# A change to a kernel

A Trainium2 kernel in Tile for eight cores. Each change is traced through the code before it is run; then its result is given, and at the end why.

## The inputs

From the reference program:

~~~python
kernel_name = 'mk_hybrid_d1_jaxref_r8_e7793c'
~~~

The reference program's inputs, by name, type and shape, before any split over the cores:

~~~text
L0_attn_a_x: bfloat16 [16, 512, 128]
L0_attn_a_Wqk: bfloat16 [128, 256]
L0_attn_a_bqk: bfloat16 [256]
L0_attn_a_Wv: bfloat16 [128, 128]
L0_attn_a_bv: bfloat16 [128]
L0_attn_a_Wn: bfloat16 [128, 16]
L0_attn_a_bn: bfloat16 [16]
L0_attn_a_Wo: bfloat16 [128, 128]
L0_attn_a_bo: bfloat16 [128]
L0_attn_b_wq: bfloat16 [128, 128]
L0_attn_b_bq: bfloat16 [128]
L0_attn_b_wk: bfloat16 [128, 128]
L0_attn_b_bk: bfloat16 [128]
L0_attn_b_wv: bfloat16 [128, 128]
L0_attn_b_bv: bfloat16 [128]
L0_attn_b_wo: bfloat16 [128, 128]
L0_attn_b_bo: bfloat16 [128]
L0_ffn_router_w: bfloat16 [128, 16]
L0_ffn_gate_w: bfloat16 [16, 128, 128]
L0_ffn_up_w: bfloat16 [16, 128, 128]
L0_ffn_down_w: bfloat16 [16, 128, 128]
~~~

## The kernel

This version passes the check below.

~~~python
import numpy as np
import concourse.bass as bass
import concourse.tile as tile
from concourse import mybir
from concourse.libnrt import (
    PhysicalAddress,
    get_dma_mask_from_physical,
    logical_to_physical_core_id,
)
from concourse.kernels.custom_comms.operand import DstId, remote_transfer
F32 = mybir.dt.float32
F16 = mybir.dt.float16
BF = mybir.dt.bfloat16
U32 = mybir.dt.uint32
A = mybir.AluOpType
AF = mybir.ActivationFunctionType
AX = mybir.AxisListType
GROUPS = [list(range(8))]
EPS = 1e-5
CAP = 1280.0
HOLD = (0, 6)
NB, NT, D, E, H = 2, 4, 128, 16, 16
SCALE = float(1.0 / np.sqrt(np.float32(8.0)))
def input_shard_spec():
    return {"L0_attn_a_x": (("core_a", "core_b", "hbm"), None, None)}
def _consts():
    p = np.arange(128)
    c16, c32 = {}, {}
    c16["tri"] = (p[:, None] < p[None, :]).astype(np.float32)
    c16["ones"] = np.ones((128, 128), np.float32)
    c16["amask"] = ((p % 64)[:, None] <= np.arange(64)[None, :]).astype(np.float32)
    c16["bd"] = (p[:, None] // 8 == p[None, :] // 8).astype(np.float32)
    r = np.arange(96)
    c16["bm"] = ((p // 8)[:, None] == (r // 6)[None, :]).astype(np.float32)
    c16["bms"] = c16["bm"] / 16
    c16["sx"] = np.full((128, 1), 1 / 16, np.float32)
    c16["id"] = np.eye(128, dtype=np.float32)
    c32["id"] = np.eye(128, dtype=np.float32)
    c32["pm"] = np.stack([((p // 8) % 4 == j) for j in range(4)], 1).astype(np.float32)
    c32["it"] = (p[:, None] + 128 * np.arange(4)[None, :]).astype(np.float32)
    c32["i16"] = np.tile(np.arange(16, dtype=np.float32)[None], (128, 1))
    return c16, c32
def _pack(d, dtype):
    off, cur, parts = {}, 0, []
    for k, v in d.items():
        off[k] = (cur, v.shape[1])
        cur += v.shape[1]
        parts.append(v)
    return np.concatenate(parts, 1).astype(dtype), off
def kernel(tc, ins, outs):
    nc = tc.nc
    I = {k[3:]: v for k, v in ins.items()}
    out = outs[0]
    V, S, G, T = nc.vector, nc.scalar, nc.gpsimd, nc.tensor
    n16, o16 = _pack(_consts()[0], np.float16)
    n32, o32 = _pack(_consts()[1], np.float32)
    d16 = nc.inline_tensor(n16, name="cst16")
    d32 = nc.inline_tensor(n32, name="cst32")
    lt = nc.inline_tensor(((np.arange(128) // 16)[None, :] < np.arange(8)[:, None]).astype(np.float32) / 16, name="ltab")
    from contextlib import ExitStack, nullcontext
    with ExitStack() as es:
        cp = es.enter_context(tc.sbuf_pool(name="cp", bufs=1))
        wk = es.enter_context(tc.sbuf_pool(name="wk", bufs=2))
        ps = es.enter_context(tc.psum_pool(name="ps", bufs=1))
        dr = es.enter_context(tc.tile_pool(name="dr", bufs=1, space=bass.MemoryType.DRAM))
        def two(shape, dtype=F32, name="two"):
            return ps.tile(shape, dtype, name=name, tag="two", bufs=3)
        def one(shape, dtype=F32, name="one"):
            return ps.tile(shape, dtype, name=name, tag="one", bufs=2)
        X = [cp.tile([128, NT, D], F32, name=f"X{b}") for b in range(NB)]
        xb = [cp.tile([128, NT, D], BF, name=f"xb{b}") for b in range(NB)]
        for b in range(NB):
            nc.sync.dma_start(out=xb[b][:], in_=I["attn_a_x"][b].rearrange("(p c) d -> p c d", c=NT))
        c16 = cp.tile([128, n16.shape[1]], F16, name="c16")
        c32 = cp.tile([128, n32.shape[1]], F32, name="c32")
        nc.scalar.dma_start(out=c16[:], in_=d16[:, :])
        nc.scalar.dma_start(out=c32[:], in_=d32[:, :])
        def C16(k):
            o, n = o16[k]
            return c16[:, o:o + n]
        def C32(k):
            o, n = o32[k]
            return c32[:, o:o + n]
        def load(key, shape, src, eng):
            t = cp.tile(shape, BF, name="w_" + key)
            eng.dma_start(out=t[:], in_=src)
            return t
        Wqk = load("Wqk", [128, 256], I["attn_a_Wqk"][:, :], nc.scalar)
        Wn = load("Wn", [128, 16], I["attn_a_Wn"][:, :], nc.scalar)
        Wv = load("Wv", [128, 128], I["attn_a_Wv"][:, :], nc.scalar)
        rows = cp.tile([1, 784], BF, name="rows")
        ro, cur = {}, 0
        for k in ["attn_a_bqk", "attn_a_bn", "attn_b_bq", "attn_b_bk", "attn_b_bv", "attn_b_bo"]:
            ro[k] = (cur, I[k].shape[0])
            cur += I[k].shape[0]
        def row(k, lo=0, n=None):
            o, m = ro[k]
            return rows[:, o + lo:o + lo + (n or m)]
        def rowload(k):
            nc.sync.dma_start(out=row(k), in_=I[k][:].rearrange("(o n) -> o n", o=1))
        for k in ["attn_a_bqk", "attn_a_bn"]:
            rowload(k)
        bkv = cp.tile([128, 2, 128], BF, name="bkv")
        boa = cp.tile([128, 128], BF, name="boa")
        nc.sync.dma_start(out=bkv[:, 0, :], in_=I["attn_a_bqk"][128:256].partition_broadcast(128))
        nc.sync.dma_start(out=bkv[:, 1, :], in_=I["attn_a_bv"][:].partition_broadcast(128))
        nc.sync.dma_start(out=boa[:], in_=I["attn_a_bo"][:].partition_broadcast(128))
        Wo = load("Wo", [128, 128], I["attn_a_Wo"][:, :], nc.sync)
        wb4 = [load(k, [128, 128], I["attn_b_" + k][:, :], nc.sync) for k in ["wq", "wk", "wv", "wo"]]
        Rw = load("rw", [128, 16], I["ffn_router_w"][:, :], nc.sync)
        for k in ["attn_b_bq", "attn_b_bk", "attn_b_bv", "attn_b_bo"]:
            rowload(k)
        Wg = load("wg", [128, E, 128], I["ffn_gate_w"].rearrange("e d h -> d e h"), nc.sync)
        Wu = load("wu", [128, E, 128], I["ffn_up_w"].rearrange("e d h -> d e h"), nc.sync)
        Wd = load("wd", [128, E, 128], I["ffn_down_w"].rearrange("e d h -> d e h"), nc.sync)
        pid = nc.sync.partition_id()
        ltm = cp.tile([128, 1], F32, name="ltm")
        nc.sync.dma_start(out=ltm[:], in_=lt[bass.ds(pid, 1), :].rearrange("o p -> p o"))
        onesb = cp.tile([1, 128], BF, name="onesb")
        V.memset(onesb[:], 1.0)
        zz = cp.tile([128, 512], F16, name="zz")
        V.memset(zz[:], 0.0)
        def warm(n):
            zp = one([128, 512], name="zp")
            for _ in range(n):
                T.matmul(zp[:], lhsT=zz[:, 0:128], rhs=zz[:], start=True, stop=True)
        warm(16)
        mh = cp.tile([128, 4], F32, name="mh")
        V.memset(mh[:], -0.5)
        idb = cp.tile([128, 128], BF, name="idb")
        V.tensor_copy(out=idb[:], in_=C16("id"))
        Wnr = cp.tile([128, 16, 8], BF, name="Wnr")
        V.tensor_copy(out=Wnr[:], in_=Wn[:].unsqueeze(2).to_broadcast([128, 16, 8]))
        bnr = cp.tile([1, 16, 8], BF, name="bnr")
        V.tensor_copy(out=bnr[:], in_=row("attn_a_bn").unsqueeze(2).to_broadcast([1, 16, 8]))
        bc = cp.tile([128, 8], F32, name="bc")
        def bias_cols(lo, cols):
            p = one([128, 8], name="bcp")
            for i, c in enumerate(cols):
                T.matmul(p[:, i:i + 1], lhsT=c, rhs=onesb[:, 0:1], start=True, stop=True)
            V.tensor_copy(out=bc[:, lo:lo + len(cols)], in_=p[:, 0:len(cols)])
        WbT = cp.tile([128, 4, 128], BF, name="WbT")
        Rwc = cp.tile([128, 16], F32, name="Rwc")
        ltk = cp.tile([128, 128], F16, name="ltk")
        def early_setup():
            bias_cols(0, [row("attn_a_bqk", 0, 128), row("attn_a_bqk", 128, 128), bnr[:].rearrange("o a b -> o (a b)")])
            V.tensor_scalar(out=bc[:, 5:6], in0=bc[:, 2:3], scalar1=-1.0, scalar2=None, op0=A.mult)
        def late_setup():
            pm = one([128, 16], name="rwm")
            T.matmul(pm[:], lhsT=C16("ones"), rhs=Rw[:], start=True, stop=True)
            V.tensor_copy(out=Rwc[:], in_=Rw[:])
            V.scalar_tensor_tensor(out=Rwc[:], in0=pm[:], scalar=-1.0 / D, in1=Rwc[:], op0=A.mult, op1=A.add)
            bias_cols(3, [row("attn_b_bq"), row("attn_b_bk")])
            wtp = one([128, 4, 128], BF, name="wtp")
            for i in range(4):
                T.transpose(wtp[:, i, :], wb4[i][:], idb[:])
            S.copy(out=WbT[:], in_=wtp[:])
        vpad = []
        def pads():
            for b in range(NB):
                vpad.append([wk.tile([128, 2, NT, 128], F16, name=f"vpad{b}{q}", tag="h", bufs=18) for q in range(2)])
                for q in range(2):
                    G.memset(vpad[b][q][:].rearrange("p a b c -> p (a b c)"), 0.0)
        def bias(bank, r):
            T.matmul(bank, lhsT=onesb[:], rhs=r.unsqueeze(1).to_broadcast([1, NT, 128]), start=True, stop=False,
                     skip_group_check=True)
        def norm(b, nat=False, src=None):
            rs, nm = yield from norm1(b, src)
            return (yield from norm2(b, rs, nm, nat, src))
        pow_mark, xn_mark, sm_mark = {}, {}, {}
        def norm1(b, src=None):
            st = wk.tile([128, NT, 6], F32, name="st")
            mv = wk.tile([128, NT, 2], F32, name="mv")
            for i in range(NT):
                V.bn_stats(out=st[:, i, :], in_=(src or X[b])[:, i, :])
            for i in range(NT):
                V.bn_aggr(out=mv[:, i, :], in_=st[:, i, :])
            yield
            rs = wk.tile([128, NT], F32, name="rs")
            V.tensor_scalar(out=rs[:], in0=mv[:, :, 1], scalar1=EPS, scalar2=None, op0=A.add)
            pow_mark[b] = G.tensor_tensor(out=rs[:], in0=rs[:], in1=mh[:], op=A.pow)
            return rs, mv
        def norm2(b, rs, mv, nat=False, src=None):
            nm = wk.tile([128, NT], F32, name="nmr")
            with tc.issue_after(xn_mark[0].ins) if nat and b == 1 else nullcontext():
                V.scalar_tensor_tensor(out=nm[:], in0=mv[:, :, 0], scalar=-1.0, in1=rs[:], op0=A.mult, op1=A.mult)
            xn = wk.tile([128, NT, D], F16, name="xn")
            for i in range(NT):
                if i < 2:
                    S.activation(out=xn[:, i, :], in_=(src or X[b])[:, i, :], func=AF.Identity, scale=rs[:, i:i + 1],
                                 bias=nm[:, i:i + 1])
                else:
                    xn_mark[b] = V.tensor_scalar(out=xn[:, i, :], in0=(src or X[b])[:, i, :], scalar1=rs[:, i:i + 1],
                                                 scalar2=nm[:, i:i + 1], op0=A.mult, op1=A.add)
            yield
            tp = one([128, NT, D], F16, name="tp")
            for i in range(NT):
                T.transpose(tp[:, i, :], xn[:, i, :], C16("id"))
            xT = wk.tile([128, NT * D], F16, name="xT", bufs=4)
            if nat:
                S.copy(out=xT[:].rearrange("d (p i) -> d i p", i=NT), in_=tp[:])
            else:
                S.copy(out=xT[:], in_=tp[:].rearrange("p a b -> p (a b)"))
            return xT
        def attn_a(b):
            xT = yield from norm(b, True, xb[b])
            warm(2)
            pa = two([128, 2, 512], name="pa")
            T.matmul(pa[:, 0, :], lhsT=Wnr[:].rearrange("p a b -> p (a b)"), rhs=xT[:], start=True, stop=True)
            T.matmul(pa[:, 1, :], lhsT=Wqk[:, 0:128], rhs=xT[:], start=True, stop=True)
            en = wk.tile([128, 512], F32, name="en", tag="f32a")
            S.activation(out=en[:], in_=pa[:, 0, :], func=AF.Exp, scale=-1.0, bias=bc[:, 5:6])
            qT = wk.tile([128, 512], F16, name="qTa")
            V.scalar_tensor_tensor(out=qT[:], in0=pa[:, 1, :], scalar=bc[:, 0:1], in1=en[:], op0=A.add, op1=A.mult)
            yield
            pk = one([128, 512], name="pk")
            T.matmul(pk[:], lhsT=Wqk[:, 128:256], rhs=xT[:], start=True, stop=True)
            warm(3)
            kT = wk.tile([128, 512], F16, name="kTa")
            S.activation(out=kT[:], in_=pk[:], func=AF.Identity, bias=bc[:, 1:2])
            qTm = wk.tile([128, 4, 512], F16, name="qTm", tag="qTm")
            for j in range(4):
                V.tensor_scalar(out=qTm[:, j, :], in0=qT[:], scalar1=C32("pm")[:, j:j + 1], scalar2=None, op0=A.mult)
            yield
            sm = {}
            def scores(gp, cpi):
                sp = two([128, 2, 2, 4, 64], name="sp")
                for c in range(2):
                    ch = cpi * 2 + c
                    for sub in range(2):
                        t0 = ch * 128 + sub * 64
                        for gg in range(2):
                            g = gp * 2 + gg
                            T.matmul(sp[sub * 64:sub * 64 + 64, gg, c, :, :],
                                     lhsT=kT[32 * g:32 * g + 32, t0:t0 + 64],
                                     rhs=qTm[32 * g:32 * g + 32, :, t0:t0 + 64], start=True, stop=True)
                m = sm[gp, cpi] = wk.tile([128, 2, 2, 4, 64], F16, name="sm", tag="h", bufs=18)
                mask = C16("amask").unsqueeze(1).to_broadcast([128, 16, 64])
                if gp == 0:
                    S.copy(out=m[:], in_=sp[:])
                    mv = m[:].rearrange("p a b j t -> p (a b j) t")
                    sm_mark[b] = G.tensor_tensor(out=mv, in0=mv, in1=mask, op=A.mult)
                else:
                    V.tensor_tensor(out=m[:], in0=sp[:], in1=mask, op=A.mult)
            scores(0, 0)
            yield
            scores(0, 1)
            yield
            pkv = two([128, 2, NT, 128], name="pkv")
            for i in range(NT):
                xi = xT[:, i * 128:(i + 1) * 128]
                T.matmul(pkv[:, 0, i, :], lhsT=xi, rhs=Wqk[:, 128:256], start=True, stop=True)
                T.matmul(pkv[:, 1, i, :], lhsT=xi, rhs=Wv[:], start=True, stop=True)
            kv = wk.tile([128, 2, NT, 128], F16, name="kv", tag="kv")
            V.tensor_tensor(out=kv[:], in0=pkv[:], in1=bkv[:].unsqueeze(2).to_broadcast([128, 2, NT, 128]), op=A.add)
            vv = kv[:, 1].rearrange("p c (g j d) -> p c g j d", g=4, j=4)
            vp = vpad[b]
            for j in range(4):
                V.tensor_copy(out=vp[j // 2][:, j % 2].rearrange("p c (g j d) -> p c g j d", g=4, j=4)[:, :, :, j, :],
                              in_=vv[:, :, :, j, :])
            yield
            scores(1, 0)
            yield
            if b == 0:
                cx = [one([128, NT, 64], name="cx")[:] for _ in range(2)]
            else:
                t = two([128, 2, 512], name="cx")
                cx = [t[:, q, 0:256].rearrange("p (c t) -> p c t", c=NT) for q in range(2)]
            def ctx(gs, cs):
                for c in cs:
                    for g in gs:
                        for j in range(4):
                            for sub in range(2):
                                T.matmul(cx[sub][32 * g:32 * g + 32, c, :],
                                         lhsT=vp[j // 2][sub * 64:sub * 64 + 64, j % 2, c, 32 * g:32 * g + 32],
                                         rhs=sm[g // 2, c // 2][sub * 64:sub * 64 + 64, g % 2, c % 2, j, :],
                                         start=(g < 2 and c == 0 and j == 0), stop=False, skip_group_check=True)
            ctx((0, 1), (0, 1))
            yield
            stt = wk.tile([128, 8, 128], F16, name="stt")
            V.memset(stt[:, 0, :], 0.0)
            stp = two([128, 8, 128], name="stp")
            for n in range(1, 8):
                full, half = n // 2, n % 2
                items = [(i, 0, 128) for i in range(full)] + ([(full, 0, 64)] if half else [])
                for q, (i, lo, hi) in enumerate(items):
                    T.matmul(stp[:, n, :], lhsT=kv[lo:hi, 0, i, :], rhs=kv[lo:hi, 1, i, :],
                             start=(q == 0), stop=(q == len(items) - 1))
            V.tensor_tensor(out=stt[:, 1:8, :], in0=stp[:, 1:8, :], in1=C16("bd").unsqueeze(1).to_broadcast([128, 7, 128]),
                            op=A.mult)
            G.tensor_tensor(out=X[b][:], in0=xb[b][:], in1=boa[:].unsqueeze(1).to_broadcast([128, NT, D]), op=A.add)
            yield
            scores(1, 1)
            yield
            ctx((0, 1), (2, 3))
            yield
            for half in range(2):
                m = slice(64 * half, 64 * half + 64)
                for sub in range(2):
                    for c in range(NT):
                        T.matmul(cx[sub][m, c, :], lhsT=stt[:, c * 2 + sub, m],
                                 rhs=qT[:, c * 128 + sub * 64:c * 128 + sub * 64 + 64],
                                 start=(c == 0 and half == 1), stop=False, skip_group_check=True)
            yield
            ctx((2, 3), (0, 1))
            yield
            ctx((2, 3), (2, 3))
            yield
            cT = wk.tile([128, NT, 2, 64], F16, name="cT")
            for sub in range(2):
                if sub == 0:
                    S.copy(out=cT[:, :, sub, :], in_=cx[sub])
                else:
                    V.tensor_copy(out=cT[:, :, sub, :], in_=cx[sub])
            py = one([128, NT, D], name="py")
            for i in range(NT):
                T.matmul(py[:, i, :], lhsT=cT[:].rearrange("d c s t -> d (c s t)").rearrange("d (p i) -> d i p", i=NT)[:, i, :], rhs=Wo[:], start=True, stop=True)
            V.tensor_tensor(out=X[b][:], in0=X[b][:], in1=py[:], op=A.add)
        def route(f, b, oh, osum):
            tp = one([128, NT, D], name="tpx")
            for i in range(NT):
                T.transpose(tp[:, i, :], X[b][:, i, :], C32("id"))
            xT32 = wk.tile([128, NT * D], F32, name="xT32", tag="f32a")
            S.copy(out=xT32[:], in_=tp[:].rearrange("p a b -> p (a b)"))
            yield
            f.rs[b], f.nm[b] = yield from norm1(b)
            pl = one([128, NT, E], name="pl")
            for i in range(NT):
                T.matmul(pl[:, i, :], lhsT=xT32[:, i * 128:(i + 1) * 128], rhs=Rwc[:], start=True, stop=True)
            yield
            l = wk.tile([128, NT, E], F32, name="l")
            V.tensor_copy(out=l[:], in_=pl[:])
            m8 = wk.tile([128, NT, 8], F32, name="m8")
            ix = wk.tile([128, NT, 8], U32, name="ix")
            for i in range(NT):
                V.max(out=m8[:, i, :], in_=l[:, i, :])
            for i in range(NT):
                V.max_index(out=ix[:, i, :], in_max=m8[:, i, :], in_values=l[:, i, :])
            yield
            f.sel[b] = l, m8
            xf = wk.tile([128, NT, 2], F32, name="xf")
            V.tensor_copy(out=xf[:], in_=ix[:, :, 0:2])
            V.tensor_tensor(out=oh[:], in0=xf[:].unsqueeze(3).to_broadcast([128, NT, 2, E]),
                            in1=C32("i16").unsqueeze(1).unsqueeze(1).to_broadcast([128, NT, 2, E]), op=A.is_equal)
            with nc.allow_low_precision(reason="counts of at most 4 are exact"):
                V.tensor_reduce(out=osum, in_=oh.rearrange("p i k e -> p (k e) i"), op=A.add, axis=AX.X)
        def weigh(f, b):
            l, m8 = f.sel[b]
            rs = f.rs[b]
            xT = yield from norm2(b, rs, f.nm[b])
            ls = wk.tile([128, NT, E + 2], F32, name="ls")
            top = m8[:, :, 0:1]
            V.tensor_tensor(out=ls[:, :, 0:E], in0=l[:], in1=top.to_broadcast([128, NT, E]), op=A.subtract)
            V.tensor_tensor(out=ls[:, :, E:E + 2], in0=m8[:, :, 0:2], in1=top.to_broadcast([128, NT, 2]), op=A.subtract)
            yield
            V.tensor_tensor(out=ls[:], in0=ls[:], in1=rs[:].unsqueeze(2).to_broadcast([128, NT, E + 2]), op=A.mult)
            th = wk.tile([128, NT, E + 2], F32, name="th")
            S.activation(out=th[:], in_=ls[:], func=AF.Tanh, scale=0.5)
            V.tensor_scalar(out=ls[:], in0=th[:], scalar1=-1.0, scalar2=1.0, op0=A.mult, op1=A.add)
            V.reciprocal(out=ls[:], in_=ls[:])
            V.scalar_tensor_tensor(out=ls[:], in0=th[:], scalar=1.0, in1=ls[:], op0=A.add, op1=A.mult)
            yield
            sm = wk.tile([128, NT], F32, name="smx")
            V.tensor_reduce(out=sm[:], in_=ls[:, :, 0:E], op=A.add, axis=AX.X)
            V.reciprocal(out=sm[:], in_=sm[:])
            pk = wk.tile([128, NT, 2], F32, name="pkk")
            V.tensor_tensor(out=pk[:], in0=ls[:, :, E:E + 2], in1=sm[:].unsqueeze(2).to_broadcast([128, NT, 2]), op=A.mult)
            return xT, pk
        class Round:
            pass
        def routing(f, b):
            yield from route(f, b, f.oh[:, b], f.osum[:, b, :])
        def weights(f, b):
            f.xT[b], pk = yield from weigh(f, b)
            V.tensor_tensor(out=f.ohp[:, b * NT:(b + 1) * NT], in0=f.oh[:, b],
                            in1=pk[:].unsqueeze(3).to_broadcast([128, NT, 2, E]), op=A.mult)
        def new_round(rnd):
            f = Round()
            f.rnd = rnd
            f.oh = cp.tile([128, NB, NT, 2, E], F16, name=f"oh{rnd}")
            f.osum = cp.tile([128, NB, 32], F16, name=f"osum{rnd}")
            f.ohp = cp.tile([128, NB * NT, 2, E], F32, name=f"ohp{rnd}")
            f.xT, f.sel, f.rs, f.nm, f.h = [None] * NB, {}, {}, {}, {}
            return f
        def exchange(f, todo):
            rnd, ohs, osum, ohp = f.rnd, f.oh, f.osum, f.ohp
            pc = one([128, 32], name="pc")
            for b in range(NB):
                T.matmul(pc[:], lhsT=C16("ones"), rhs=osum[:, b, :], start=(b == 0), stop=(b == 1))
            mine = cp.tile([16, 32], F16, name=f"mine{rnd}")
            every = cp.tile([128, 32], F16, name=f"every{rnd}")
            V.tensor_copy(out=mine[:], in_=pc[0:16, :])
            with tc.collective(replica_groups=GROUPS, shared_outs=[every[:]], sems=1) as cc:
                (recv,) = cc.sems
                inc = cc.remote_dma_broadcast_einops(every[:], mine[:], remote_sem=recv, repeat="R p f -> S (R p) f")
                cc.wait_inc(recv, inc, acquire=[every[:]])
            together(*[weights(f, b) for b in todo])
            pr = one([128, NB, NT, 32], name="pr")
            prf = pr[:].rearrange("p b i e -> p (b i) e")
            for b in range(NB):
                oc = ohs[:, b].rearrange("p i k e -> p i (k e)")
                T.matmul(pr[:, b], lhsT=C16("tri"), rhs=osum[:, b:b + 1, :].to_broadcast([128, NT, 32]), start=(b == 0),
                         stop=False, skip_group_check=True)
                for j in range(NT - 1):
                    T.matmul(pr[:, b, j + 1:NT], lhsT=C16("id"), rhs=oc[:, j:j + 1, :].to_broadcast([128, NT - 1 - j, 32]),
                             start=False, stop=(b == 0 and j == 2), skip_group_check=True)
            T.matmul(pr[:, 1], lhsT=C16("ones"), rhs=osum[:, 0:1, :].to_broadcast([128, NT, 32]), start=False, stop=False,
                     skip_group_check=True)
            T.matmul(prf, lhsT=ltk[:], rhs=every[:].unsqueeze(1).to_broadcast([128, NB * NT, 32]), start=False, stop=True,
                     skip_group_check=True)
            kp = wk.tile([128, 2, E, NB * NT], F16, name="kp", bufs=1)
            V.scalar_tensor_tensor(out=kp[:].rearrange("p k e i -> p i k e"),
                                   in0=prf.rearrange("p i (k e) -> p i k e", k=2), scalar=CAP, in1=ohp[:], op0=A.is_lt,
                                   op1=A.mult)
            pw = one([128, 128], name="pw")
            for k in range(2):
                f.mark_pe = T.matmul(pw[:], lhsT=kp[:, k].rearrange("p e i -> p (e i)"), rhs=C16("id"), start=(k == 0),
                                   stop=(k == 1))
            wT = wk.tile([128, 128], F16, name="wT", bufs=1)
            f.mark_v = V.tensor_copy(out=wT[:], in_=pw[:])
            wdr = dr.tile([E, NB, 512], F16, name=f"wdr{rnd}")
            nc.sync.dma_start(out=wdr[:].rearrange("e b (i t) -> (e b i) t", i=NT), in_=wT[:])
            f.wb = [cp.tile([128, E, 512], F16, name=f"wb{b}", tag=f"wb{b}") for b in range(NB)]
            for b in range(NB):
                for q in range(4):
                    nc.sync.dma_start(out=f.wb[b][:, q * 4:q * 4 + 4],
                                      in_=wdr[q * 4:q * 4 + 4, b, :].partition_broadcast(128))
        def hidden(f, b):
            for ep in range(E // 2):
                g = two([128, 2, 512], name="g")
                u = two([128, 2, 512], name="u")
                n = b * 8 + ep
                with tc.issue_after(f.mark_pe.ins) if n >= HOLD[f.rnd] + 2 else nullcontext():
                    for k in range(2):
                        T.matmul(g[:, k, :], lhsT=Wg[:, ep * 2 + k, :], rhs=f.xT[b][:], start=True, stop=True)
                    for k in range(2):
                        T.matmul(u[:, k, :], lhsT=Wu[:, ep * 2 + k, :], rhs=f.xT[b][:], start=True, stop=True)
                sg = wk.tile([128, 2, 512], F16, name="sg")
                S.activation(out=sg[:], in_=g[:], func=AF.Silu)
                h = f.h[b, ep] = wk.tile([128, 2, 512], F16, name="h", tag="h", bufs=18)
                with tc.issue_after(f.mark_v.ins) if n >= HOLD[f.rnd] else nullcontext():
                    V.tensor_tensor(out=h[:], in0=u[:], in1=sg[:], op=A.mult)
                yield
        def down(f, b):
            last = f.rnd == 1 and b == 1
            split, per = (4, 2) if last else (8, NT)
            ys = [one([128, per, D], name="y") for _ in range(NT // per)]
            def mm(eps, tiles):
                for ep in eps:
                    h = f.h[b, ep]
                    for k in range(2):
                        for i in tiles:
                            T.matmul(ys[i // per][:, i % per, :], lhsT=h[:, k, i * 128:(i + 1) * 128],
                                     rhs=Wd[:, ep * 2 + k, :], start=(ep == (b == 0) and k == 0 and i % per == 0),
                                     stop=(ep == 7 - (b == 0) and k == 1),
                                     skip_group_check=True)
            def scale(eng, ep):
                h = f.h[b, ep]
                eng.tensor_tensor(out=h[:], in0=h[:], in1=f.wb[b][:, ep * 2:ep * 2 + 2, :], op=A.mult)
            if b == 0:
                for ep in range(0, E // 2, 2):
                    scale(G, ep)
                    scale(V, ep + 1)
                    mm([ep + 1], range(NT))
                    yield
                    mm([ep], range(NT))
                    yield
            else:
                for ep in range(E // 2):
                    scale(G if ep in (0, 3) else V, ep)
                    if ep < split:
                        mm([ep], range(NT))
                    yield
            if f.rnd == 0:
                V.tensor_tensor(out=X[b][:], in0=X[b][:], in1=ys[0][:], op=A.add)
            for q in range(NT // per if f.rnd else 0):
                mm(range(split, E // 2), range(q * per, q * per + per))
                finish(b, ys[q], b + q, q * per, per)
        als = [cp.tile([128, 8, n * D], BF, name=f"al{q}") for q, n in enumerate((NT, 2, 2))]
        def clear(q):
            G.memset(als[q][:].rearrange("p r f -> p (r f)"), 0.0)
        def to_root(logical, slot):
            phys = [logical_to_physical_core_id(logical - logical % 8 + r, slot, trn_type="TRN2") for r in range(8)]
            return phys[0], sum(get_dma_mask_from_physical(p, phys[0]).bit_count() for p in phys)
        def finish(b, y, piece, lo, n):
            yo = cp.tile([128, n * D], BF, name=f"yo{piece}")
            V.tensor_tensor(out=yo[:].rearrange("p (i d) -> p i d", i=n), in0=X[b][:, lo:lo + n, :], in1=y[:], op=A.add)
            al, cc = als[piece], f2.cc
            recv = cc.sems[piece]
            for arm in tc.SwitchCoreId([mybir.EngineType.Pool]):
                rank = arm.logical % 8
                root, total = to_root(arm.logical, arm.node_id_4)
                pa = PhysicalAddress.from_phys(root)
                cc.remote_dma_fused([remote_transfer(
                    dst_ids=[DstId(rid=pa.rid, pnc=pa.pnc)],
                    dma_engine_mask=get_dma_mask_from_physical(arm.pa.phys, root),
                    remote_sem=recv.sem, src=yo[:], dst=al[:, rank, :])])
                if rank == 0:
                    cc.wait_inc(recv, total, acquire=[al[:]])
            ov = out.rearrange("(r b) (p c) d -> b p r (c d)", b=NB, c=NT)
            for q, eng in enumerate((nc.sync, nc.scalar if piece else nc.sync)):
                eng.dma_start(out=ov[b][:, q * 4:q * 4 + 4, lo * D:(lo + n) * D], in_=al[:, q * 4:q * 4 + 4, :])
        def pre_b(f, b):
            xT = yield from norm(b)
            yield
            def banks(name, shape):
                if b == 1:
                    return [one([128] + shape, name=name)[:] for _ in range(2)]
                t = two([128, 2] + shape, name=name)
                return [t[:, 0], t[:, 1]]
            pq = banks("pq", [512])
            qT = wk.tile([128, 512], F16, name="qTb")
            kT = wk.tile([128, 512], F16, name="kTb")
            for q, (t, w) in enumerate(((qT, 0), (kT, 1))):
                T.matmul(pq[q], lhsT=WbT[:, w, :], rhs=xT[:], start=True, stop=True)
                S.activation(out=t[:], in_=pq[q], func=AF.Identity, bias=bc[:, 3 + q:4 + q])
            yield
            pv = banks("pv", [NT, 128])
            qv = wk.tile([128, 2, NT, 128], F16, name="qv", tag="kv")
            for q, (r, w) in enumerate((("attn_b_bq", 0), ("attn_b_bv", 2))):
                bias(pv[q], row(r))
                for i in range(NT):
                    T.matmul(pv[q][:, i, :], lhsT=xT[:, i * 128:(i + 1) * 128], rhs=WbT[:, w, :], start=False, stop=True,
                             skip_group_check=True)
                S.copy(out=qv[:, q], in_=pv[q])
                yield
            qm = wk.tile([128, 4, 512], F16, name="qm", tag="qTm")
            for j in range(4):
                (G if b == 1 or j == 3 else V).tensor_scalar(out=qm[:, j, :], in0=qT[:], scalar1=C32("pm")[:, j:j + 1], scalar2=None, op0=A.mult)
            kk = wk.tile([128, 512], F16, name="kk")
            V.tensor_tensor(out=kk[:, 0:256], in0=kT[:, 0:256], in1=kT[:, 256:512], op=A.add)
            V.tensor_tensor(out=kk[:, 256:512], in0=kT[:, 0:256], in1=kT[:, 256:512], op=A.subtract)
            f.qm, f.kk, f.qv, f.oT, f.kT = qm, kk, qv, None, kT
            f.M = wk.tile([128, NT, H], F32, name="M")
        def score_b(f, b):
            qm, kk, M = f.qm, f.kk, f.M
            for qt in range(NT):
                for gp in range(2):
                    for j in range(4):
                        sc = two([128, 2, 512], name="sc")
                        for gg in range(2):
                            g = gp * 2 + gg
                            T.matmul(sc[:, gg, :], lhsT=qm[32 * g:32 * g + 32, j, qt * 128:(qt + 1) * 128],
                                     rhs=kk[32 * g:32 * g + 32, :], start=True, stop=True)
                        ab = wk.tile([128, 2, 256], F16, name="ab", bufs=3)
                        S.activation(out=ab[:], in_=sc[:, :, 256:512], func=AF.Abs)
                        for gg in range(2):
                            h = 4 * (gp * 2 + gg) + j
                            junk = wk.tile([128, 256], F16, name="junk", bufs=6)
                            V.tensor_tensor_reduce(out=junk[:], in0=sc[:, gg, 0:256], in1=ab[:, gg, :], op0=A.add,
                                                   op1=A.max, scale=1.0, scalar=-3.0e38, accum_out=M[:, qt, h:h + 1])
                        yield
        def select_b(f, b):
            qv, kT, M = f.qv, f.kT, f.M
            pm = one([16, 512], name="pmt")
            for qt in range(NT):
                T.transpose(pm[:, qt * 128:(qt + 1) * 128], M[:, qt, :], C32("id"))
            yield
            t8 = wk.tile([16, 8], F32, name="t8")
            i8 = wk.tile([16, 8], U32, name="i8")
            V.max(out=t8[:], in_=pm[:])
            V.max_index(out=i8[:], in_max=t8[:], in_values=pm[:])
            f8 = wk.tile([16, 8], F32, name="f8")
            V.tensor_copy(out=f8[:], in_=i8[:])
            hid = C16("id")[0:16, 0:16].unsqueeze(2).to_broadcast([16, 16, 6])
            bi = wk.tile([16, 16, 6], F16, name="bi")
            bx = wk.tile([16, 16, 6], F16, name="bx")
            V.tensor_tensor(out=bi[:], in0=f8[:, 0:6].unsqueeze(1).to_broadcast([16, 16, 6]), in1=hid, op=A.mult)
            V.scalar_tensor_tensor(out=bx[:], in0=t8[:, 0:6].unsqueeze(1).to_broadcast([16, 16, 6]), scalar=-0.5, in1=hid,
                                   op0=A.mult, op1=A.mult)
            yield
            pi = one([128, 96], name="pi")
            T.matmul(pi[:], lhsT=C16("ones")[0:16, :], rhs=bi[:].rearrange("h a u -> h (a u)"), start=True, stop=True)
            o = wk.tile([128, NT, 96], F16, name="o")
            V.tensor_tensor(out=o[:], in0=pi[:].unsqueeze(1).to_broadcast([128, NT, 96]),
                            in1=C32("it").unsqueeze(2).to_broadcast([128, NT, 96]), op=A.is_equal)
            yield
            pqs = one([128, 96], name="pqs")
            for i in range(NT):
                T.matmul(pqs[:], lhsT=qv[:, 0, i, :], rhs=o[:, i, :], start=(i == 0), stop=(i == NT - 1))
            qb = wk.tile([128, 96], F16, name="qb")
            V.tensor_tensor(out=qb[:], in0=pqs[:], in1=C16("bm"), op=A.mult)
            yield
            pss = one([128, NT, 96], name="pss")
            T.matmul(pss[:], lhsT=C16("ones")[0:16, :],
                     rhs=bx[:].rearrange("h a u -> h (a u)").unsqueeze(1).to_broadcast([16, NT, 96]), start=True, stop=False,
                     skip_group_check=True)
            for i in range(NT):
                T.matmul(pss[:, i, :], lhsT=kT[:, i * 128:(i + 1) * 128], rhs=qb[:], start=False, stop=True,
                         skip_group_check=True)
            eT = wk.tile([128, NT, 96], F16, name="eT")
            S.activation(out=eT[:], in_=pss[:], func=AF.Exp, scale=SCALE)
            yield
            po = one([96, NT, 128], F16, name="po")
            for i in range(NT):
                T.transpose(po[:, i, :], o[:, i, :], C16("id"))
            oT = wk.tile([96, NT, 128], F16, name="oT")
            S.copy(out=oT[:], in_=po[:])
            yield
            pcx = one([128, 96], name="pcx")
            for i in range(NT):
                T.matmul(pcx[:], lhsT=qv[:, 1, i, :], rhs=eT[:, i, :], start=(i == 0), stop=(i == NT - 1))
            cb = wk.tile([128, 96], F16, name="cb")
            V.tensor_tensor(out=cb[:], in0=pcx[:], in1=C16("bms"), op=A.mult)
            yield
            pcw = one([96, 132], name="pcw")
            for i in range(NT):
                T.matmul(pcw[:, 128:129], lhsT=eT[:, i, :], rhs=C16("sx"), start=(i == 0), stop=(i == NT - 1))
            sme = wk.tile([96, 1], F32, name="sme")
            V.reciprocal(out=sme[:], in_=pcw[:, 128:129])
            T.matmul(pcw[:, 0:128], lhsT=cb[:], rhs=WbT[:, 3, :], start=True, stop=True, skip_group_check=True)
            cw = wk.tile([96, 128], F16, name="cw")
            V.tensor_scalar(out=cw[:], in0=pcw[:, 0:128], scalar1=sme[:], scalar2=None, op0=A.mult)
            yield
            py = one([128, NT, D], name="pyb")
            bias(py[:], row("attn_b_bo"))
            for i in range(NT):
                T.matmul(py[:, i, :], lhsT=oT[:, i, :], rhs=cw[:], start=False, stop=True, skip_group_check=True)
            V.tensor_tensor(out=X[b][:], in0=X[b][:], in1=py[:], op=A.add)
        def together(*gens):
            live = [g if isinstance(g, tuple) else (g, 1) for g in gens]
            while live:
                for g in list(live):
                    for _ in range(g[1]):
                        if next(g[0], live) is live:
                            live.remove(g)
                            break
        def take(gen, n):
            for _ in range(n):
                next(gen, None)
        f1, f2 = new_round(0), new_round(1)
        a0, a1 = attn_a(0), attn_a(1)
        take(a0, 2)
        take(a1, 2)
        with tc.issue_after(xn_mark[1].ins):
            early_setup()
        pads()
        for _ in range(6):
            next(a0), next(a1)
        with tc.issue_after(xn_mark[1].ins):
            late_setup()
        together(a0, a1)
        with tc.issue_after(sm_mark[1].ins):
            G.tensor_copy(out=ltk[:], in_=ltm[:].to_broadcast([128, 128]))
        together(routing(f1, 0), routing(f1, 1))
        exchange(f1, [0, 1])
        together(hidden(f1, 0))
        together(down(f1, 0))
        together(hidden(f1, 1))
        b0, b1 = Round(), Round()
        together(pre_b(b0, 0), (down(f1, 1), 2))
        s0, p1 = score_b(b0, 0), pre_b(b1, 1)
        take(p1, 3)
        take(s0, 12)
        take(p1, 1)
        take(s0, 3)
        take(p1, 1)
        take(s0, 3)
        take(p1, 1)
        take(s0, 4)
        take(p1, 1)
        together(s0)
        s1 = score_b(b1, 1)
        def steps(gen, ratio):
            for _ in gen:
                take(s1, ratio)
        steps(select_b(b0, 0), 1)
        steps(routing(f2, 0), 1)
        steps(weights(f2, 0), 1)
        with tc.issue_after(pow_mark[0].ins):
            for q in range(3):
                clear(q)
        together(s1)
        together(select_b(b1, 1))
        together(routing(f2, 1))
        exchange(f2, [1])
        with tc.collective(replica_groups=GROUPS, shared_outs=[al[:] for al in als], sems=3) as f2.cc:
            together(hidden(f2, 0))
            together(down(f2, 0))
            together(hidden(f2, 1))
            together(down(f2, 1))
~~~

## The check

Each version is built for the chip and then run in the instruction-level simulator with its race detector on. The run must end, and the outputs must be finite and agree with the reference within bounds. A version can fail by a data race, a semaphore race, a deadlock, NaN or inf, wrong values, a read of memory that it has not written, or a refusal by the build. The simulator fills memory that was never written with NaN and refuses most reads of bytes that still belong to an earlier tile. Tile gives a tile its slot at its first write; tiles of one tag take their slots in the order in which the code first writes them, while other ready work may be reordered; a deadlock over slots is found when the kernel is built.

## Change 1, to the kernel above

~~~diff
--- before.py
+++ after.py
@@ -19,6 +19,7 @@
 EPS = 1e-5
 CAP = 1280.0
 HOLD = (0, 6)
+FOLD = (0, 2)
 NB, NT, D, E, H = 2, 4, 128, 16, 16
 SCALE = float(1.0 / np.sqrt(np.float32(8.0)))
 def input_shard_spec():
@@ -530,26 +531,61 @@
             kk = wk.tile([128, 512], F16, name="kk")
             V.tensor_tensor(out=kk[:, 0:256], in0=kT[:, 0:256], in1=kT[:, 256:512], op=A.add)
             V.tensor_tensor(out=kk[:, 256:512], in0=kT[:, 0:256], in1=kT[:, 256:512], op=A.subtract)
+            f.k4 = wk.tile([128, 256], F16, name="k4")
+            V.tensor_tensor(out=f.k4[:, 0:128], in0=kk[:, 0:128], in1=kk[:, 128:256], op=A.add)
+            V.tensor_tensor(out=f.k4[:, 128:256], in0=kk[:, 0:128], in1=kk[:, 128:256], op=A.subtract)
             f.qm, f.kk, f.qv, f.oT, f.kT = qm, kk, qv, None, kT
             f.M = wk.tile([128, NT, H], F32, name="M")
         def score_b(f, b):
-            qm, kk, M = f.qm, f.kk, f.M
+            qm, kk, k4, M = f.qm, f.kk, f.k4, f.M
+            def reduce(sums, ab, qt, gp, j, scale):
+                for gg in range(2):
+                    h = 4 * (gp * 2 + gg) + j
+                    n = ab.shape[2]
+                    junk = wk.tile([128, 256], F16, name="junk", bufs=6)
+                    V.tensor_tensor_reduce(out=junk[:, 0:n], in0=sums(gg), in1=ab[:, gg, :], op0=A.add, op1=A.max,
+                                           scale=scale, scalar=-3.0e38, accum_out=M[:, qt, h:h + 1])
+            def refold(sc, ab):
+                fl = sc[:, 0, :].rearrange("p (g s k) -> p g s k", g=2, s=2)
+                T.matmul(fl, lhsT=C16("id"), rhs=ab[:, :, 0:128].unsqueeze(2).to_broadcast([128, 2, 2, 128]),
+                         start=False, stop=False, skip_group_check=True)
+                T.matmul(fl[:, :, 0], lhsT=C16("id"), rhs=ab[:, :, 128:256], start=False, stop=False,
+                         skip_group_check=True)
+                T.matmul(fl[:, :, 1], lhsT=nid[:], rhs=ab[:, :, 128:256], start=False, stop=True,
+                         skip_group_check=True)
+                ab2 = wk.tile([128, 2, 128], F16, name="ab2", bufs=3)
+                S.activation(out=ab2[:], in_=fl[:, :, 1], func=AF.Abs)
+                return lambda gg: fl[:, gg, 0], ab2
+            late = None
             for qt in range(NT):
                 for gp in range(2):
                     for j in range(4):
                         sc = two([128, 2, 512], name="sc")
+                        fold = j in FOLD
                         for gg in range(2):
                             g = gp * 2 + gg
-                            T.matmul(sc[:, gg, :], lhsT=qm[32 * g:32 * g + 32, j, qt * 128:(qt + 1) * 128],
-                                     rhs=kk[32 * g:32 * g + 32, :], start=True, stop=True)
-                        ab = wk.tile([128, 2, 256], F16, name="ab", bufs=3)
-                        S.activation(out=ab[:], in_=sc[:, :, 256:512], func=AF.Abs)
-                        for gg in range(2):
-                            h = 4 * (gp * 2 + gg) + j
-                            junk = wk.tile([128, 256], F16, name="junk", bufs=6)
-                            V.tensor_tensor_reduce(out=junk[:], in0=sc[:, gg, 0:256], in1=ab[:, gg, :], op0=A.add,
-                                                   op1=A.max, scale=1.0, scalar=-3.0e38, accum_out=M[:, qt, h:h + 1])
+                            q = qm[32 * g:32 * g + 32, j, qt * 128:(qt + 1) * 128]
+                            k = kk[32 * g:32 * g + 32, :]
+                            if fold:
+                                T.matmul(sc[:, 1, gg * 256:gg * 256 + 256], lhsT=q, rhs=k[:, 256:512], start=(gg == 0),
+                                         stop=(gg == 1), skip_group_check=True)
+                                T.matmul(sc[:, 0, gg * 256:gg * 256 + 256], lhsT=q, rhs=k4[32 * g:32 * g + 32, :],
+                                         start=(gg == 0), stop=False, skip_group_check=True)
+                            else:
+                                T.matmul(sc[:, gg, :], lhsT=q, rhs=k, start=True, stop=True)
+                        ab = wk.tile([128, 2, 256], F16, name="ab", bufs=4)
+                        S.activation(out=ab[:], func=AF.Abs, in_=sc[:, 1, :].rearrange("p (g k) -> p g k", g=2) if fold
+                                     else sc[:, :, 256:512])
+                        if late is not None:
+                            reduce(*refold(*late[:2]), *late[2:], 0.5)
+                            late = None
+                        if fold:
+                            late = sc, ab, qt, gp, j
+                        else:
+                            reduce(lambda gg, sc=sc: sc[:, gg, 0:256], ab, qt, gp, j, 1.0)
                         yield
+            if late is not None:
+                reduce(*refold(*late[:2]), *late[2:], 0.5)
         def select_b(f, b):
             qv, kT, M = f.qv, f.kT, f.M
             pm = one([16, 512], name="pmt")
@@ -640,7 +676,9 @@
         with tc.issue_after(xn_mark[1].ins):
             late_setup()
         together(a0, a1)
+        nid = cp.tile([128, 128], F16, name="nid")
         with tc.issue_after(sm_mark[1].ins):
+            G.tensor_scalar(out=nid[:], in0=C16("id"), scalar1=-1.0, scalar2=None, op0=A.mult)
             G.tensor_copy(out=ltk[:], in_=ltm[:].to_broadcast([128, 128]))
         together(routing(f1, 0), routing(f1, 1))
         exchange(f1, [0, 1])
~~~

### Trace

1. Hunks in order.
- `FOLD = (0, 2)` is a new constant that selects j 0 and 2.
- `pre_b` gains `f.k4`, [128,256] F16 in `wk`, written by two VectorE ops.
- `score_b` gains `reduce`, `refold` and `late`. For folded j the layout of the two PSUM banks of `sc` (tag `two`, bufs 3) changes, `ab` goes from 3 to 4 bufs, and `ab2` (bufs 3) is new.
- `nid`, [128,128] F16 in `cp`, is written on GpSimd before routing.
- No semaphore or collective is touched.

2. Is the algebra the same? Let s0, s1 be the scores against `kk[:, 0:128]` and `kk[:, 128:256]`, and a0, a1 the halves of `ab`.
- `k4` gives s0+s1 in columns 0:128 and s0-s1 in 128:256 of each gg block.
- The first `refold` matmul adds a0 to both parts. The second adds a1 to part 0, and the third, through `nid` = -identity, subtracts a1 from part 1.
- Part 0 is (s0+a0)+(s1+a1) and part 1 is (s0+a0)-(s1+a1). Part 0 plus the absolute value of part 1 is twice the larger.
- With scale 0.5 on the sum, M holds max(s+a), the old quantity. The `scalar=-0.5` in `select_b` still fits.

The Trainium skill does not say how `scale` enters this reduction. On the reading that it multiplies the combined value, the numbers agree.

3. Does rounding alter the top six? `k4` rounds once more to F16, and `ab2` rounds a value of similar size to the scores. The matmuls add a0 and a1 in fp32. Errors are near 2^-11 relative, like those already made by `kk` and `ab`. A near tie could flip in half of the heads. This is possible but not shown by the code.

4. Do the accumulation bits work? Bank 0 of a folded `sc` is 512 fp32.
- gg=0 has `start=(gg == 0)` true, which clears the bank and writes columns 0:256.
- gg=1 has start false, finds clear bits in 256:512, and overwrites.
- All 512 columns on four quadrants then have bits set, so the three `start=False` matmuls of `refold` add.

The PSUM page of the Trainium skill states this zero region and bit rule. Bank 1 follows the same pattern and is only read. Values are as intended.

5. Does `late` hold too many slots of `two`? Trip 0 (qt 0, gp 0, j 0): sc0 is written, `ab` read from bank 1, `late` set. Trip 1 (j 1): sc1 is written, then sc0 is refolded and reduced, then sc1 reduced. Trip 2 writes sc2 and sets `late`; trip 3 clears it. The last trip (qt 3, gp 1, j 3) is not folded, so `late` ends as None. At most two of three slots are live. Between yields, `pre_b(b1, 1)` takes `one` banks because `b == 1`, and `select_b`, `routing` and `weights` take `one` or none. No slot cycle appears.

6. Are the SBUF buffers safe? `ab` of trip 0 is read in trip 1, when one newer `ab` exists, against 4 slots. `ab2` is consumed in the same `reduce`. `junk[:, 0:n]` is only written. `nid` is created and written before any `score_b` generator is advanced, and the closure finds it then. `C16("id")` was loaded by DMA, so its GpSimd read has a writer. Growth is 1024 for `k4`, 1024 for `ab`, 1536 for `ab2` and 256 for `nid`, under 4 KiB, while the large tiles (`h` 36 KiB, `wb` 32 KiB, `als` 16 KiB, weights 12 KiB) leave wide room.

7. Are operands legal? `refold` writes 512 columns in one bank at most. `rhs` with the zero step is [128,2,2,128], matching `fl`. The `reduce` call reads one PSUM tensor, `fl[:, gg, 0]`, and SBUF `ab2`, which respects the one-PSUM-input rule. GpSimd only touches SBUF. ACT reading part 1 and VectorE reading part 0 share a bank, but VectorE needs `ab2` from ACT, so they are ordered.

8. Do the folded score matmuls keep row tiles apart? `q = qm[32 * g:32 * g + 32, ...]` has K=32, so g chooses the row tile. In trip 0, gp 0: gg=0 is rows 0-31 and gg=1 is rows 32-63.
- Before the change, `sc[:, gg, :]` gave row tile 0 bank 0 and row tile 1 bank 1.
- Folded, the four issues are: row 0 to bank 1 (columns 0:256), row 0 to bank 0, row 1 to bank 1 (columns 256:512), row 1 to bank 0.

Each bank is now written by two different row tiles on all four quadrants.

9. What orders row 0 into bank 1 against row 1 into bank 1? Both are TensorE instructions of one tile, so only queue order links them; no semaphore wait stands between. The PSUM page of the Trainium skill says that different row tiles may not access one bank at the same time, that software must synchronise them, and that disjoint columns do not help: the pairing raises `PSUM_COLLISION`, or gives wrong sums.

One matmul lies between the pair. Matmuls start and complete in program order, by the TensorE page, and two on the same row tile share their rows. By that argument row 1 into bank 1 begins after row 0 into bank 0 has begun, hence after row 0 into bank 1 has streamed. Its tail may still be draining when row 1 starts, since the drain overlaps the next matmul. The spacing is therefore a matter of timing and is not a wait.

10. Does the other pair fare better? Row 0 into bank 0 and row 1 into bank 0 are separated by row 1 into bank 1, which runs beside row 0 into bank 0. Row 1 into bank 0 must follow its own row tile's predecessor, which completes no earlier than row 0 into bank 0. This is again spacing by queue order alone. For gp 1 the row tiles are 64-95 and 96-127, with the same pattern. Sixteen of the 32 trips per batch are folded, so the pattern occurs from the first trip.

11. Do the `refold` matmuls add to this? They have K=128 and span every row group, so they overlap every row tile rather than being disjoint from one.

12. Weighing. Algebra, bits, slots, space and operands close. Rounding of the selection is a small risk. The leading fault is the shared bank: two row tiles write `sc[:, 1, ...]` and `sc[:, 0, ...]` without any wait, in the first folded trip. The interposed matmul may suffice if the detector credits in-order completion, which leaves a real chance of a pass. The forecast is a PSUM bank conflict reported between TensorE row tiles.

Verdict before the run: it fails with a data race (chance of passing: 45 in 100).

### Result

The version failed with a data race.

~~~text
concourse.bass_interp.WorkerRaceCondition: Worker process crashed during simulation: 1 (exit code 1), 2 (exit code 1), 3 (exit code 1), 4 (exit code 1), 5 (exit code 1), 6 (exit code 1), 7 (exit code 1), 8 (exit code 1)
Worker 1 raised bass_rust.PsumBankConflict: PSUM bank conflict (core 0): PE WRITE(sc_1377) and the earlier PE WRITE(sc_1377) both use PSUM bank 5, partitions 0-31, and nothing orders them: the earlier instruction is PE instruction #1394 and engine PE is only synchronized with PE instructions through #1382. PSUM collision: two Tensor Engine matmuls from different row tiles (stationary operands at SBUF partitions 0 and 32, tiling mode 32x128) write the same PSUM bank quadrant (partitions 0-127 and 0-127) without ordering. The PE array runs different row tiles of one tiling mode concurrently; on  [cut]
Prior Instruction I-1378 :  PE Matmult wait:S[DVE_88]>=183 out=[dt.float32@sc_1377_set+512:[[1024, 128], [1, 256]]] in=[dt.float16@kk_1343_set+256:[[512, 32], [1, 256]], dt.float16@qm_1338_set:[[2048, 32], [1, 128]]] start_tensor_calc=True stop_tensor_calc=False tile_size=(32, 128) tile_position=(0, 0) ldweights=False  layer=timed_kernel
Current Instruction I-1380 :  PE Matmult out=[dt.float32@sc_1377_set+768:[[1024, 128], [1, 256]]] in=[dt.float16@kk_1343_set+16640:[[512, 32], [1, 256]], dt.float16@qm_1338_set+65536:[[2048, 32], [1, 128]]] start_tensor_calc=False stop_tensor_calc=True tile_size=(32, 128) tile_position=(32, 0) ldweights=False  layer=timed_kernel
Prior Instruction Traceback:
File "kernel.py", line 692, in kernel
take(s0, 12)
File "kernel.py", line 666, in take
next(gen, None)
File "kernel.py", line 570, in score_b
T.matmul(sc[:, 1, gg * 256:gg * 256 + 256], lhsT=q, rhs=k[:, 256:512], start=(gg == 0),
Current
~~~

## Trying a fix

Steps 8 and 9: I-1378 at row tile 0 and I-1380 at row tile 32 write `sc_1377` at +512 and +768, both bank 1, without a wait. The repair gives each `gg` its own bank, holding both `k4` and difference scores, which also parts the `sc[:, 0, ...]` pair.

~~~diff
--- before.py
+++ after.py
@@ -547,11 +547,12 @@
                                            scale=scale, scalar=-3.0e38, accum_out=M[:, qt, h:h + 1])
             def refold(sc, ab):
-                fl = sc[:, 0, :].rearrange("p (g s k) -> p g s k", g=2, s=2)
-                T.matmul(fl, lhsT=C16("id"), rhs=ab[:, :, 0:128].unsqueeze(2).to_broadcast([128, 2, 2, 128]),
-                         start=False, stop=False, skip_group_check=True)
-                T.matmul(fl[:, :, 0], lhsT=C16("id"), rhs=ab[:, :, 128:256], start=False, stop=False,
-                         skip_group_check=True)
-                T.matmul(fl[:, :, 1], lhsT=nid[:], rhs=ab[:, :, 128:256], start=False, stop=True,
-                         skip_group_check=True)
+                fl = sc[:, :, 0:256].rearrange("p g (s k) -> p g s k", s=2)
+                for gg in range(2):
+                    T.matmul(fl[:, gg], lhsT=C16("id"), rhs=ab[:, gg, 0:128].unsqueeze(1).to_broadcast([128, 2, 128]),
+                             start=False, stop=False, skip_group_check=True)
+                    T.matmul(fl[:, gg, 0], lhsT=C16("id"), rhs=ab[:, gg, 128:256], start=False, stop=False,
+                             skip_group_check=True)
+                    T.matmul(fl[:, gg, 1], lhsT=nid[:], rhs=ab[:, gg, 128:256], start=False, stop=True,
+                             skip_group_check=True)
                 ab2 = wk.tile([128, 2, 128], F16, name="ab2", bufs=3)
                 S.activation(out=ab2[:], in_=fl[:, :, 1], func=AF.Abs)
@@ -568,13 +569,12 @@
                             k = kk[32 * g:32 * g + 32, :]
                             if fold:
-                                T.matmul(sc[:, 1, gg * 256:gg * 256 + 256], lhsT=q, rhs=k[:, 256:512], start=(gg == 0),
-                                         stop=(gg == 1), skip_group_check=True)
-                                T.matmul(sc[:, 0, gg * 256:gg * 256 + 256], lhsT=q, rhs=k4[32 * g:32 * g + 32, :],
-                                         start=(gg == 0), stop=False, skip_group_check=True)
+                                T.matmul(sc[:, gg, 256:512], lhsT=q, rhs=k[:, 256:512], start=True, stop=True,
+                                         skip_group_check=True)
+                                T.matmul(sc[:, gg, 0:256], lhsT=q, rhs=k4[32 * g:32 * g + 32, :], start=False,
+                                         stop=False, skip_group_check=True)
                             else:
                                 T.matmul(sc[:, gg, :], lhsT=q, rhs=k, start=True, stop=True)
                         ab = wk.tile([128, 2, 256], F16, name="ab", bufs=4)
-                        S.activation(out=ab[:], func=AF.Abs, in_=sc[:, 1, :].rearrange("p (g k) -> p g k", g=2) if fold
-                                     else sc[:, :, 256:512])
+                        S.activation(out=ab[:], func=AF.Abs, in_=sc[:, :, 256:512])
                         if late is not None:
                             reduce(*refold(*late[:2]), *late[2:], 0.5)
~~~

Only one row tile now writes each bank before `refold`, whose full-height matmuls wait for `ab`; the kernel already mixes such modes in `cx`. The first write clears the bank's bits, the second overwrites columns 0:256, and `refold` adds there. Slots and SBUF space are unchanged. What remains is hidden so far: the sense of `scale=0.5` and near ties moved by F16 rounding. A pass is more likely than not. Chance of passing: 77 in 100.

The patched version passed the check.

The pass confirms that the bank layout was the fault. The folding algebra, the `scale` reading and the F16 rounding met the bounds on the drawn inputs; rare near ties stay open, and the patched version was not run on a chip. The patch cures the fault at both pairs of writes. It keeps the fold and gives up only the `refold` matmuls that spanned both `gg`: six now replace three.

## Why change 1 failed

The rule comes from the message and the PSUM page: different row tiles of one tiling mode may write one bank quadrant only if something orders them. Queue order does not count, although the columns are disjoint. Before the change, `sc[:, gg, :]` protected these lines with one bank per row tile.

A chip may be exposed too: the PSUM page measured such row-tile pairs ending in error 1004 at four or more columns per matmul, and these write 256 each. Whether the one matmul between this pair spaces it enough was not tried on a chip.

The trace in hindsight. Steps 8 and 9 decided it: they found the pair of row tiles with only queue order between them.

The result settles step 12's doubt, "if the detector credits in-order completion": between these two row tiles it does not. The timing argument of steps 9 and 10 was a guess about the chip and stays open. Step 3's rounding doubt also applies to the patched version, which keeps the folded sums and met the bounds.

To carry over. When matmuls from different row tiles of one tiling mode are re-laid in PSUM, check that no two row tiles write the same bank quadrant unless a wait or an explicit drain orders them. A bank for each row tile is the simple way; disjoint columns and queue order did not satisfy the check here.
